# A change to a kernel

A Trainium2 kernel in raw Bass. Each change is traced through the code before it is run; then its result is given, and at the end why.

## The inputs

The reference program's inputs, by name, type and shape:

~~~text
x: float32 [32, 56, 128]
ctx_1024: float32 [32, 1500, 128]
L0_attn_w_qkv: float32 [384, 128]
L0_attn_w_proj: float32 [128, 128]
L0_attn_b_proj: float32 [128]
L0_xattn_wq: float32 [128, 128]
L0_xattn_wk: float32 [128, 128]
L0_xattn_wv: float32 [128, 128]
L0_xattn_w_proj: float32 [128, 128]
L0_xattn_b_proj: float32 [128]
L0_ffn_bn_gamma: float32 [128]
L0_ffn_bn_beta: float32 [128]
L0_ffn_w_q: float32 [2048, 128]
L0_ffn_keys_p: float32 [8, 32, 2, 128]
L0_ffn_down: float32 [8192, 128]
L0_ffn_up: float32 [8192, 128]
~~~

## The kernel

This version passes the check below. Parts that the changes do not touch are left out, as marked.

~~~python
import concourse.bass as bass
from concourse import mybir
from contextlib import ExitStack
F32 = mybir.dt.float32
F16 = mybir.dt.float16
U16 = mybir.dt.uint16
ALU = mybir.AluOpType
ACT = mybir.ActivationFunctionType
AX = mybir.AxisListType
B, T, C = 32, 56, 128
CTX = 1500
HEADS, HD = 16, 8
NH, NK, TOPK = 8, 32, 8
TP = 64
PAIRS = B // 2
AHEAD = 3
LOOPED = PAIRS - 2 * AHEAD
TOK = B * T
VW = 2 * HD + 2
ROWS = 125
NT = CTX // ROWS
# ... lines 22 to 28 stand in the diff
DUOS = TOK // (2 * TILE)
EXPERTS = NK * NK
U, V = 128, 8
HK = NH * TOPK
NCAND = 20
# ... lines 34 to 37 left out
PACK_A = [("wq", C), ("wqs", C), ("wk", C), ("wks", C), ("wv", C), ("wproj", C),
          ("xwq", C), ("xwk", C), ("xwv", C), ("xproj", C), ("ident", C), ("cos", 2 * TP), ("sin", 2 * TP),
          ("slot", 4), ("bias1", C), ("bias2", C), ("gamma", 1), ("beta", 1)]
PACK_B = [("keys", 2 * NH * NK), ("down", EXPERTS), ("up", EXPERTS)]
def columns(pack):
    at, out = 0, {}
    for name, n in pack:
        out[name] = (at, at + n)
        at += n
    return out, at
class Chain:
    def __init__(self, eng, sem):
        self.eng, self.sem, self.base, self.n = eng, sem, 0, 0
    def did(self, ins):
        ins.then_inc(self.sem, 1)
        self.n += 1
        return ins
    def wait(self, but=0):
        self.eng.wait_ge(self.sem, self.base + self.n - but)
    def wait_apart(self, stand, but=0):
        self.wait(but)
        self.eng.sem_inc(stand, 1)
    def enter(self, i, per_pass):
        self.start, self.per_pass = self.n, per_pass
        self.base = i * per_pass
# ... lines 63 to 69 stand in the diff
        def sb(name, shape, dt=F32):
            return stack.enter_context(nc.sbuf_tensor(name, shape, dt))
        def sem(name):
            return stack.enter_context(nc.semaphore(name))
        KA = sb("KA", [128, na])
# ... lines 75 to 80 left out
        XA = sb("XA", [128, 4 * PAIRS * C])
        def xpart(n):
            return XA[:, n * PAIRS * C:(n + 1) * PAIRS * C].rearrange("p (a c) -> p a c", c=C)
        x0 = xpart(0)
        fwq = XA[:, 0:2 * NH * C]
        xl2T = XA[:, PAIRS * C:2 * PAIRS * C]
        x1 = xpart(2)
        q2T = XA[:, 3 * PAIRS * C:4 * PAIRS * C]
        xn_ = sb("xn", [128, PAIRS, C])
        x2 = sb("x2", [128, PAIRS, C])
        x2T = sb("x2T", [128, TOK])
        xlT = sb("xlT", [128, TOK])
# ... lines 93 to 96 left out
        A2 = sb("A2", [128, C])
        Wvp = sb("Wvp", [128, C])
        Wsim = sb("Wsim", [128, 2 * NH * NK])
        CTXF = 2 * NT * C
        ARENA = RING * CTXF + 2 * CTXF + 2 * CTX + NT * 128 + 1536
        AR = sb("AR", [128, ARENA])
        used = [0]
        def take(n):
            at = used[0]
            used[0] += n
            assert used[0] <= ARENA, (used[0], ARENA)
            return AR[:, at:at + n]
        ring = [take(CTXF).rearrange("p (b t c) -> p b t c", b=2, t=NT) for _ in range(RING)]
        after_ring = used[0]
        ctxT = [take(2 * CTX).rearrange("p (b g m) -> p b g m", b=2, g=NG) for _ in range(2)]
        prob2 = [take(CTX) for _ in range(2)]
        prob2T = take(NT * 128).rearrange("p (t n) -> p t n", t=NT)
        q2 = [take(128) for _ in range(2)]
# ... lines 115 to 117 left out
        xc = [take(C) for _ in range(2)]
# ... lines 119 to 123 left out
        prob1 = [take(HEADS * TP).rearrange("p (h k) -> p h k", h=HEADS) for _ in range(2)]
        prob1T = take(HEADS // 2 * 128).rearrange("p (h n) -> p h n", n=128)
        vx = [take(2 * HEADS // 2 * VW).rearrange("p (b h d) -> p b h d", b=2, d=VW) for _ in range(2)]
        att = take(C)
        attT = take(C)
        used[0] = 0
        gelu = take(V * TOK).rearrange("p (v n) -> p v n", v=V)
        pick_u = take(U * TILE // 2).bitcast(F16).rearrange("p (n u) -> p n u", u=U)
# ... lines 132 to 141 left out
        xbn = sb("xbn", [128, 2, TILE])
        x2s = sb("x2s", [128, 2, TILE])
        val = sb("val", [128, 2, 2, NH, TOPK])
        idx = sb("idx", [128, 2, 2, NH, TOPK], U16)
        idf = sb("idf", [128, 2, 2, NH, TOPK])
        cand = sb("cand", [128, 2, NH, NCAND])
        cexp = sb("cexp", [128, NCAND, 2, NH])
        best = sb("best", [128, 2, NH, TOPK])
        pos = sb("pos", [128, 2, NH, TOPK], U16)
        hit = xn_[:, :, :].rearrange("p a c -> p (a c)")[:, 0:NCAND * HK].bitcast(F16).rearrange("p (c t k) -> p c t k", c=NCAND, t=2)
        ident16 = sb("ident16", [128, 128], F16)
# ... lines 153 to 169 stand in the diff
        Q_BANKS = (0, 0, 0, 7)
        T_BANKS = ((3, 4), (5, 6), (3, 4))
        T_BANKS_0 = ((1, 2),) * 3
# ... lines 173 to 179 stand in the diff
            "pads_in x_in0 x_in1 ka_in kb_in out_done ctx0 ctx1 ctx2 ctx3 "
            "dve pool apart apart_pool zeros_done folded fold_copied "
            "ln1_var ln1_std xc_ready xcT_psum xcT_ready qk_psum rope_ready rot_q_ready s1_half kx_ready bias_added "
# ... lines 183 to 189 stand in the diff
        block = stack.enter_context(nc.Block())
        @block.sync
        def _(sp):
            sp.sem_inc(s["out_done"], 16)
            rows_out = out.rearrange("b t c -> (b t) c")
            for b in range(2):
                sp.dma_start(x0[b * TP + T:(b + 1) * TP, :, :], zeros).then_inc(s["pads_in"], 16)
            rows_in = x.rearrange("(a b) t c -> b t a c", b=2)
            def load_rows(n):
                half = slice(n * PAIRS // 2, (n + 1) * PAIRS // 2)
                for b in range(2):
                    sp.dma_start(x0[b * TP:b * TP + T, half, :], rows_in[b, :, half, :]).then_inc(s[f"x_in{n}"], 16)
            load_rows(0)
            sp.dma_start(KA[:, :], pack_a).then_inc(s["ka_in"], 16)
            load_rows(1)
            sp.dma_start(KB[:, :], pack_b).then_inc(s["kb_in"], 16)
            def load(p, slot):
                src = ctx[bass.ds(2 * p, 2), :, :].rearrange("b (p t) c -> p b t c", t=NT)
                for a, z in ((0, SPREAD), (SPREAD, ROWS)):
# ... lines 209 to 229 stand in the diff
                             res[:, :, :]).then_inc(s["out_done"], 16)
            sp.wait_ge(s["out_done"], 16 * DUOS + 16)
        @block.gpsimd
        def _(pool):
            ch = Chain(pool, s["pool"])
            for n in range(2):
                ch.did(nc.gpsimd.memset(prob1[n][:, :, T:TP], 0.0))
                ch.did(nc.gpsimd.memset(vx[n], 0.0))
            ch.wait()
            for n in range(2):
                ch.did(nc.gpsimd.memset(vx[n][0:TP, :, :, 2 * HD:2 * HD + 1], 1.0))
            ch.wait()
            for n in range(2):
                ch.did(nc.gpsimd.memset(vx[n][TP:128, :, :, 2 * HD + 1:VW], 1.0))
            ch.wait()
            pool.sem_inc(s["zeros_done"], 1)
# ... lines 246 to 248 left out
            def rotate(p, par):
                pool.wait_ge(s["rope_ready"], p + 1)
                pool.sem_inc(s["apart_pool"], 1)
                nc.gpsimd.tensor_tensor(rot_q[par], rope[:, 0:128], rope[:, 256:384], ALU.add).then_inc(s["rot_q_ready"], 1)
                nc.gpsimd.tensor_tensor(x1[:, bass.ds(p, 1), :], x0[:, bass.ds(p, 1), :],
                                        wa("bias1").rearrange("p (o c) -> p o c", o=1), ALU.add).then_inc(s["bias_added"], 1)
            rotate(0, 0)
            rotate(1, 1)
# ... lines 257 to 279 stand in the diff
                ch.did(nc.gpsimd.tensor_scalar(idf[:, t, 0], idx[:, t, 0], float(NK), 0.0, ALU.mult, ALU.add))
                ch.did(nc.gpsimd.tensor_copy(idf[:, t, 1], idx[:, t, 1]))
                ch.wait()
                for a0, na_, nb_, at in SPANS:
                    ch.did(nc.gpsimd.tensor_tensor(
                        cexp[:, at:at + na_ * nb_, t, :].rearrange("p (a b) h -> p a b h", b=nb_),
                        idf[:, t, 0, :, a0:a0 + na_].rearrange("p h (a o) -> p a o h", o=1).to_broadcast([128, na_, nb_, NH]),
                        idf[:, t, 1, :, 0:nb_].rearrange("p h (o b) -> p o b h", o=1).to_broadcast([128, na_, nb_, NH]), ALU.add))
            def experts(i, t):
                if t == 0:
                    pool.wait_ge(s["cand_ready"], 2 * i + 2)
                ch.wait()
                pool.wait_ge(s["hit_ready"], 2 * i + (t + 1))
                h4 = hit[:, :, t, :].rearrange("p c (h k) -> p c h k", h=NH)
                nc.gpsimd.tensor_tensor(h4, h4, cexp[:, :, t, :].rearrange("p c (h o) -> p c h o", o=1).to_broadcast([128, NCAND, NH, TOPK]),
                                        ALU.mult).then_inc(s["expert_ready"], 1)
            def mix(i, gated):
                pool.wait_ge(s["mix_copied"], i + 1)
                pool.wait_ge(s["h_done"], (V // 2) * (i + 1))
                if gated:
                    pool.wait_ge(s["cand_ready"], 2 * i + 5)
                pool.sem_inc(s["apart_pool"], 1)
                for t in range(2):
                    nc.gpsimd.tensor_tensor(act_w[:, t], act_w[:, t], gelu[:, :, bass.ds(i * 2 * TILE + t * TILE, TILE)], ALU.mult).then_inc(s["mixed"], 1)
# ... lines 304 to 313 left out
            with pool.Fori(0, (DUOS - 3) // 2) as i:
                ch.enter(i, 24)
                for j in range(2):
                    duo(2 * i + (1 + j))
            ch.leave((DUOS - 3) // 2)
            duo(DUOS - 2)
            duo(DUOS - 1, False)
        def within(p):
            return not isinstance(p, int) or 0 <= p < PAIRS
        def after(p, n):
            return not isinstance(p, int) or p >= n
        def before(i, n):
            return not isinstance(i, int) or i + n < DUOS
        def at(p, n):
            return isinstance(p, int) and p == n
        def self_attention(eng, step, chain=None, per_pass=0):
            for p in range(-AHEAD, AHEAD):
                step(p, p % 2)
            with eng.Fori(0, LOOPED // 2) as i:
                if chain:
                    chain.enter(i, per_pass)
                for j in range(2):
                    step(2 * i + (AHEAD + j), (AHEAD + j) % 2)
            if chain:
                chain.leave(LOOPED // 2)
            for p in range(AHEAD + LOOPED, PAIRS + 2):
# ... lines 340 to 347 stand in the diff
                nc.scalar.activation(spare[:, n:n + 1], ident[:, 0:1], function)
            def first_deviations(n):
                half = slice(n * PAIRS // 2, (n + 1) * PAIRS // 2)
                act.wait_ge(s["ln1_var"], n + 1)
                nc.scalar.activation(rstd[:, half], veps[:, half], ACT.Sqrt).then_inc(s["ln1_std"], 1)
            first_deviations(0)
            act.sem_inc(s["res_ready"], 1)
# ... lines 355 to 361 left out
            def values(p, par):
# ... lines 363 to 365 left out
                for a in range(2):
                    r = slice(a * TP, (a + 1) * TP)
# ... lines 368 to 376 left out
            def step(p, par):
                if within(p - 1):
                    softmax(p - 1, 1 - par)
                if at(p, PAIRS - 1):
                    deviations(0, PAIRS - 4, 1)
                    act.wait_ge(s["folded"], 2)
                    for n, dst in enumerate((A2, Wvp)):
                        nc.scalar.activation(dst[:, :], bank(0, n * 128, n * 128 + 128), ACT.Copy).then_inc(s["fold_copied"], 1)
                if at(p, PAIRS):
                    ctx_copies(0, 0, (0,), T_BANKS_0)
                if within(p - 2):
                    att_copy(p - 2)
                if at(p, PAIRS):
                    rows_copy(0)
                if at(p, PAIRS + 1):
                    ctx_copies(0, 0, (1,), T_BANKS_0)
                    rows_copy(1)
                if within(p):
                    values(p, par)
                if within(p + 2):
                    row_copy(p + 2, par)
                if at(p, 1):
                    first_deviations(1)
                if within(p - 1):
                    prob_copy(p - 1)
                if at(p, PAIRS):
                    queries_copy(0)
# ... lines 404 to 409 left out
            def queries_copy(g):
                act.wait_ge(s["q2_psum"], g + 1)
                nc.scalar.activation(q2T[:, g * BANK:(g + 1) * BANK], bank(Q_BANKS[g]), ACT.Copy).then_inc(s["q2_copied"], 1)
            self_attention(act, step)
            def prob_copies(p):
                for g in (0, 2):
                    act.wait_ge(s["p2T_psum"], NG * p + (g + 1))
                    nc.scalar.activation(prob2T[0:ROWS, g * TG:(g + 1) * TG, :],
                                         bank(P_BANKS[g])[0:ROWS, :].rearrange("p (t n) -> p t n", t=TG),
                                         ACT.Copy).then_inc(s["p2T_a"], 1)
            def exps(p, par):
                act.wait_ge(s["m2_ready"], p + 1)
                nc.scalar.activation(prob2[par].rearrange("p (g m) -> p g m", g=NG), PS[:, 0:NG, 0:TG * ROWS], ACT.Exp,
                                     bias=nb2[:, 0:1], scale=0.25, accum_out=sum2[:, par:par + 1]).then_inc(s["p2_ready"], 1)
            def out_copy(p):
                act.wait_ge(s["o2T_psum"], p + 1)
                nc.scalar.activation(oT, bank(7, 128, 256), ACT.Copy).then_inc(s["oT_ready"], 1)
            queries_copy(1)
            ctx_copies(0, 0, (2,), T_BANKS_0)
            rows_copy(2)
            deviations(PAIRS - 4, PAIRS, 2)
            queries_copy(2)
            table_ahead(1, ACT.Exp)
            rows_copy(3)
# ... lines 434 to 451 stand in the diff
            table_ahead(0, ACT.Sqrt)
            prob_copies(15)
            def token_copies(n0, n1):
                for n in range(n0, n1):
                    normal, g, b = TURNS[n]
                    act.wait_ge(s["t_psum"], 4 + n + 1)
                    nc.scalar.activation((xlT if normal else x2T)[:, g * 448:(g + 1) * 448].rearrange("p (a t) -> p a t", t=T),
                                         bank(b).rearrange("p (a t) -> p a t", t=TP)[:, :, 0:T], ACT.Copy).then_inc(s["t_copied"], 1)
# ... lines 460 to 470 left out
            def normed(i, t):
                act.wait_ge(s["sim_psum"], 2 * i + (t + 1))
                nc.scalar.activation(xbn[:, t, :], xlT[:, bass.ds(i * 2 * TILE + t * TILE, TILE)], ACT.Identity,
# ... lines 474 to 479 left out
            def mix_copies(i):
                act.wait_ge(s["mix_psum"], i + 2)
                for b in range(4):
                    last = nc.scalar.activation(act_w[:, :, :, b * 32:(b + 1) * 32].rearrange("p t v n -> p (t v) n"),
                                                bank(b).rearrange("p (n w) -> p w n", w=2 * V), ACT.Copy, scale=1.0 / W_UP)
# ... lines 485 to 489 left out
            def residual(i):
                for t in range(2):
                    last = nc.scalar.activation(x2s[:, t, :], x2T[:, bass.ds(i * 2 * TILE + t * TILE, TILE)], ACT.Copy)
                last.then_inc(s["x2s_ready"], 1)
            def gelus(i):
                for r in range(V // 2):
                    act.wait_ge(s["h_psum"], (V // 2) * i + (r + 1))
# ... lines 497 to 502 left out
            def first_u(i):
                act.wait_ge(s["eu8_ready"], i + 1)
                nc.scalar.activation(pick_u[:, :, 0:V], eu8[:, :, :], ACT.Relu, scale=-1.0, bias=1.0).then_inc(s["first_u"], 1)
# ... lines 506 to 529 left out
            with act.Fori(0, (DUOS - 3) // 2) as i:
# ... lines 531 to 536 left out
        def _(dve):
            ch = Chain(dve, s["dve"])
            def aggregates(p0, p1):
                ch.wait()
                for p in range(p0, p1):
                    ch.did(nc.vector.bn_aggr(mv[:, p, :], stats[:, p, :]))
            def variances(done, p0=0, p1=PAIRS):
                ch.wait()
                nc.vector.tensor_scalar_add(veps[:, p0:p1], mv[:, p0:p1, 1], LN_EPS).then_inc(s[done], 1)
            def pair_stats(src, p):
                ch.did(nc.vector.bn_stats(stats[:, bass.ds(p, 1), :].rearrange("p o c -> p (o c)"), src[:, bass.ds(p, 1), :].rearrange("p o c -> p (o c)")))
            def inverse(p0, p1):
                ch.did(nc.vector.reciprocal(rstd[:, p0:p1], rstd[:, p0:p1]))
                ch.wait()
            def layer_norm(src, p0, p1):
                for p in range(p0, p1):
                    last = nc.vector.tensor_scalar(xn_[:, p, :], src[:, p, :], mv[:, p, 0:1], rstd[:, p:p + 1], ALU.subtract, ALU.mult)
                    if p % 4 == 3 or p == p1 - 1:
                        last.then_inc(s["ln_done"], 1)
# ... lines 556 to 563 stand in the diff
            def first_norm(n):
                a, z = n * PAIRS // 2, (n + 1) * PAIRS // 2
                dve.wait_ge(s[f"x_in{n}"], 32)
                for p in range(a, z):
                    ch.did(nc.vector.bn_stats(stats[:, p, :], x0[:, p, :]))
# ... lines 569 to 576 left out
            def normed(p, par):
                nc.vector.tensor_scalar(xc[par], x0[:, bass.ds(p, 1), :].rearrange("p o c -> p (o c)"), mv[:, bass.ds(p, 1), 0],
                                        rstd[:, bass.ds(p, 1)], ALU.subtract, ALU.mult).then_inc(s["xc_ready"], 1)
            def rotate(p, par):
# ... lines 581 to 589 left out
                ch.did(nc.vector.tensor_tensor(rot_k, rope[:, 128:256], rope[:, 384:512], ALU.add))
                ch.wait()
                nc.vector.tensor_tensor(kx[par], rot_k.rearrange("p (o n) -> p o n", o=1).to_broadcast([128, 4, 128]),
                                        wa("slot").rearrange("p (g o) -> p g o", o=1).to_broadcast([128, 4, 128]), ALU.mult).then_inc(s["kx_ready"], 1)
            def softmax(p, par):
                dve.wait_ge(s["s1_psum"], p + 1)
                S = PS[:, 1:3, :].rearrange("p b (h k) -> p (b h) k", k=TP)[:, :, 0:T]
                ch.did(nc.vector.tensor_reduce(neg1[:, :], S, AX.X, ALU.max, negate=True))
                ch.wait()
                nc.vector.tensor_tensor(prob1[par][:, :, 0:T], S, neg1[:, :].rearrange("p (h o) -> p h o", o=1).to_broadcast([128, HEADS, T]),
                                        ALU.add).then_inc(s["s1_read"], 1)
            def normalise1(p):
                dve.wait_ge(s["o1_psum"], p + 1)
                o = bank(6, 0, HEADS // 2 * VW).rearrange("p (h d) -> p h d", d=VW)
                ch.did(nc.vector.reciprocal(inv1[:, :].rearrange("p (h a) -> p h a", a=2), o[:, :, 2 * HD:VW]))
                ch.wait()
# ... lines 606 to 608 left out
            def residual1(p):
                dve.wait_ge(s["y1_psum"], p + 1)
                dve.wait_ge(s["bias_added"], p + 1)
                nc.vector.tensor_tensor(x1[:, bass.ds(p, 1), :], bank(7, 128, 256).rearrange("p (o n) -> p o n", o=1),
                                        x1[:, bass.ds(p, 1), :], ALU.add).then_inc(s["x1_done"], 1)
                dve.wait_ge(s["x1_done"], p + 1)
                pair_stats(x1, p)
            def step(p, par):
                if within(p - 2):
                    normalise1(p - 2)
                if within(p + 1):
                    rotate(p + 1, 1 - par)
                if within(p + 3):
                    normed(p + 3, 1 - par)
                if within(p):
                    softmax(p, par)
                if at(p, 0):
                    first_norm(1)
                if at(p, AHEAD - 1):
                    first_inverse(1)
                if at(p, PAIRS - 2):
                    aggregates(0, PAIRS - 4)
                    variances("ln_var", 0, PAIRS - 4)
                if at(p, PAIRS - 1):
                    dve.wait_ge(s["ln_std"], 1)
                    inverse(0, PAIRS - 4)
                    layer_norm(x1, 0, 4)
                if at(p, PAIRS) or at(p, PAIRS + 1):
                    ctx_copies(0, 0, (p - PAIRS,), T_BANKS_0)
                if within(p - 2):
                    residual1(p - 2)
                if at(p, PAIRS):
                    layer_norm(x1, 4, 8)
            self_attention(dve, step, ch, 2 * 4)
# ... lines 643 to 645 left out
            def maximum(p):
                dve.wait_ge(s["s2_psum"], p + 1)
                ch.did(nc.vector.tensor_reduce(max2[:, :], PS[:, 0:NG, 0:TG * ROWS], AX.XY, ALU.max))
                ch.wait()
                nc.vector.tensor_scalar_mul(nb2[:, :], max2[:, :], -0.25).then_inc(s["m2_ready"], 1)
            def prob_copy(p, par):
                dve.wait_ge(s["p2_ready"], p + 1)
                nc.vector.reciprocal(inv2[:, par:par + 1], sum2[:, par:par + 1]).then_inc(s["dve"], 1)
                ch.n += 1
                dve.wait_ge(s["p2T_psum"], NG * p + 2)
                nc.vector.tensor_copy(prob2T[0:ROWS, TG:2 * TG, :],
                                      bank(P_BANKS[1])[0:ROWS, :].rearrange("p (t n) -> p t n", t=TG)).then_inc(s["p2T_d"], 1)
            def residual(p, par):
                dve.wait_ge(s["y2_psum"], p + 1)
                nc.vector.tensor_tensor(x2[:, bass.ds(p, 1), :], bank(7, 256, 384).rearrange("p (o n) -> p o n", o=1),
                                        x1[:, bass.ds(p, 1), :], ALU.add).then_inc(s["x2_done"], 1)
                dve.wait_ge(s["x2_done"], p + 2)
                pair_stats(x2, p)
            def normalise(p, par):
                dve.wait_ge(s["o2_psum"], p + 1)
                nc.vector.tensor_scalar(o2, bank(7, 0, 128), inv2[:, par:par + 1], None, ALU.mult).then_inc(s["o2_ready"], 1)
            ctx_copies(0, 0, (2,), T_BANKS_0)
# ... lines 668 to 671 left out
            ch.did(nc.vector.tensor_tensor(x1, x1, wa("bias2").rearrange("p (o c) -> p o c", o=1).to_broadcast([128, PAIRS, C]), ALU.add))
            ch.wait()
            dve.sem_inc(s["x2_done"], 1)
            maximum(0)
            ctx_copies(1, 1)
            prob_copy(0, 0)
            maximum(1)
            def step(p, par):
                normalise(p - 1, 1 - par)
                ctx_copies(p + 1, 1 - par)
# ... lines 682 to 693 stand in the diff
            dve.wait_ge(s["ln_std"], 3)
            inverse(0, PAIRS - 4)
            normalise(14, 0)
            layer_norm(x2, 0, 8)
            residual(14, 0)
# ... lines 699 to 701 left out
            def token_stats(g):
                dve.wait_ge(s["t_copied"], 4 + TURNS.index((1, g, g)) + 1)
                ch.did(nc.vector.bn_stats(bst[:, g, :], xlT[:, g * 448:(g + 1) * 448]))
# ... lines 705 to 714 left out
            ch.wait()
            ch.did(nc.vector.bn_aggr(bmv[:, :], bst[:, :, :].rearrange("p a b -> p (a b)")))
            ch.wait()
            nc.vector.tensor_scalar_add(bsc[:, 0:1], bmv[:, 1:2], BN_EPS).then_inc(s["bn_var"], 1)
            dve.wait_ge(s["bn_std"], 1)
            ch.did(nc.vector.reciprocal(bsc[:, 0:1], bsc[:, 1:2]))
            ch.wait()
            ch.did(nc.vector.tensor_tensor(bsc[:, 2:3], bsc[:, 0:1], wa("gamma"), ALU.mult))
            ch.wait()
            ch.did(nc.vector.tensor_tensor(bsc[:, 0:1], bmv[:, 0:1], bsc[:, 2:3], ALU.mult))
            ch.wait()
            nc.vector.tensor_tensor(bsc[:, 3:4], wa("beta"), bsc[:, 0:1], ALU.subtract).then_inc(s["bn_ready"], 1)
            dve.sem_inc(s["sim_read"], 2)
            def best_keys(i, t):
# ... lines 729 to 732 left out
                dve.sem_inc(s["apart"], 1)
                v_t, i_t = val[:, t], idx[:, t]
                sim = bank(4 + t).rearrange("p (a h k) -> p a h k", a=2, h=NH)
                def places(a, h0, h1):
                    for h in range(h0, h1):
                        ch.did(nc.vector.max_index(i_t[:, a, h, :], v_t[:, a, h, :], sim[:, a, h, :]))
# ... lines 739 to 743 left out
                ch.wait(but=2)
# ... lines 745 to 754 left out
                ch.wait(but=2 * NH - 2)
                dve.wait_ge(s["cand_ready"], 2 * i + (t + 1))
                dve.sem_inc(s["apart"], 1)
                for h in range(NH):
                    ch.did(nc.vector.max(best[:, t, h, :], cand[:, t, h, :]))
                ch.wait(but=NH)
                dve.sem_inc(s["sim_read"], 1)
                dve.sem_inc(s["index_ready"], 1)
                for half in range(2):
                    ch.wait_apart(s["apart"], but=NH // 2)
                    if half:
                        dve.sem_inc(s["best_ready"], 1)
                    for h in range(half * NH // 2, (half + 1) * NH // 2):
                        ch.did(nc.vector.max_index(pos[:, t, h, :], best[:, t, h, :], cand[:, t, h, :]))
            def mark(i, t, but=0):
                ch.wait(but)
                if after(i, 1):
                    dve.wait_ge(s["ew_psum"], i)
                nc.vector.tensor_tensor(
                    hit[:, :, t, :], pos[:, t].rearrange("p (o h) k -> p o (h k)", o=1).to_broadcast([128, NCAND, HK]),
                    iota_c[:, :, :], ALU.is_equal).then_inc(s["hit_ready"], 1)
# ... lines 776 to 780 left out
            def picks(i):
                dve.wait_ge(s["mix_psum"], i + 1)
                ch.wait()
                dve.sem_inc(s["ew_read"], 1)
                ch.did(nc.vector.tensor_tensor(pick_v[:, :, :], ev[:, :].rearrange("p (o n) -> p o n", o=1).to_broadcast([128, V, TILE]),
                                               iota_v[:, :, :], ALU.is_equal))
                nc.vector.tensor_tensor(eu8[:, :, :], eu[:, :].rearrange("p (n o) -> p n o", o=1).to_broadcast([128, TILE, V]),
                                        iota_u[:, :].rearrange("p (o v) -> p o v", o=1).to_broadcast([128, TILE, V]), ALU.bitwise_xor).then_inc(s["eu8_ready"], 1)
                ch.wait()
# ... lines 790 to 800 left out
            dve.wait_ge(s["iota_done"], 1)
# ... lines 802 to 815 left out
            dve.wait_ge(s["h_done"], (V // 2) * DUOS)
            for b in range(4):
# ... lines 818 to 825 left out
                if b == 2:
                    ch.wait()
        @block.tensor
        def _(pe):
            mm = nc.tensor.matmul
            one = dict(start=True, stop=True)
# ... lines 832 to 857 left out
            def scores1(p, par, half):
# ... lines 859 to 865 left out
                for b in range(2):
                    for g in (half, half + 2):
                        r = slice(32 * g, 32 * g + 32)
                        o = PS[b * TP:(b + 1) * TP, 1 + g // 2, (g % 2) * 256:(g % 2) * 256 + 256].rearrange("p (h k) -> p h k", k=TP)[:, :, 0:T]
                        last = mm(o, rot_q[par][r, b * TP:(b + 1) * TP], kx[par][r, :, b * TP:b * TP + T], **one)
# ... lines 871 to 874 left out
            def project1(p):
                pe.wait_ge(s["attT_ready"], p + 1)
                mm(bank(7, 128, 256), attT, wa("wproj"), **one).then_inc(s["y1_psum"], 1)
# ... lines 878 to 884 left out
            def products1(p, par):
                pe.wait_ge(s["xcT_ready"], min(p + 4, PAIRS) if isinstance(p, int) else p + 4)
                pe.wait_ge(s["vx_ready"], 2 * p + 2)
                for h in range(HEADS // 2):
                    if h % 4 == 0:
                        pe.wait_ge(s["p1T_ready"], 2 * p + (1 + h // 4))
                    for b in range(2):
                        last = mm(bank(6, h * VW, (h + 1) * VW)[b * TP:(b + 1) * TP, :],
                                  prob1T[:, h, b * TP:(b + 1) * TP], vx[par][:, b, h, :], **one)
                last.then_inc(s["o1_psum"], 1)
            def arrived(slot, use):
                pe.wait_ge(s[f"ctx{slot}"], 32 * use)
            def fold_projections():
                pe.wait_ge(s["rope_ready"], PAIRS)
                mm(bank(0, 0, 128), wa("xwq"), wa("xwk"), **one).then_inc(s["folded"], 1)
                mm(bank(0, 128, 256), wa("xwv"), wa("xproj"), **one).then_inc(s["folded"], 1)
            def fold_keys(n0, n1):
                pe.wait_ge(s["kb_in"], 32)
                for n in range(n0, n1):
# ... lines 904 to 910 stand in the diff
                            if g:
                                pe.wait_ge(s["cT_d" if b == 0 else "cT_a"], g)
                        for k in range(TG):
                            last = nc.tensor.transpose(bank(banks[g][b], k * ROWS, (k + 1) * ROWS), ring[slot][0:ROWS, b, g * TG + k, :],
                                                       ident[0:ROWS, 0:ROWS])
                        last.then_inc(s[f"cT_psum{b}"], 1)
# ... lines 917 to 925 left out
            def queries(g):
# ... lines 927 to 929 left out
                elif g < 3:
# ... lines 931 to 933 left out
                mm(bank(Q_BANKS[g]), A2[:, :], xl2T[:, g * BANK:(g + 1) * BANK], **one).then_inc(s["q2_psum"], 1)
            def step(p, par):
                if at(p, PAIRS - 1):
                    fold_projections()
                if at(p, PAIRS):
                    arrived(0, 1)
                    pe.wait_ge(s["s1_read"], PAIRS)
                    ctx_transposes(0, 0, (0,), T_BANKS_0)
                if within(p + 1):
                    projections(p + 1, 1 - par)
                if within(p):
                    scores1(p, par, 0)
                if within(p - 2):
                    turn1(p - 2)
                if within(p + 2):
                    turn_rows(p + 2, par)
                if within(p):
                    scores1(p, par, 1)
                if at(p, PAIRS):
                    turn_four(0)
                if at(p, PAIRS + 1):
                    ctx_transposes(0, 0, (1,), T_BANKS_0)
                    turn_four(1)
                if within(p - 2):
                    project1(p - 2)
                if within(p - 1):
                    prob_transposes(p - 1, 1 - par)
                if within(p + 1):
                    values(p + 1, 1 - par)
                if within(p - 1):
                    products1(p - 1, 1 - par)
# ... lines 965 to 980 stand in the diff
                for g in range(NG):
                    for k in range(TG):
                        t = g * TG + k
                        last = nc.tensor.transpose(bank(P_BANKS[g], k * 128, k * 128 + 128)[0:ROWS, :],
                                                   prob2[par][:, t * ROWS:(t + 1) * ROWS], ident)
                    last.then_inc(s["p2T_psum"], 1)
                for g in range(NG):
                    if g == 1:
                        pe.wait_ge(s["p2T_d"], p + 1)
                    else:
                        pe.wait_ge(s["p2T_a"], 2 * p + (1 if g == 0 else 2))
                    for t in range(g * TG, (g + 1) * TG):
                        for b in range(2):
                            last = mm(bank(7, 0, 128)[b * TP:(b + 1) * TP, :], prob2T[0:ROWS, t, b * TP:(b + 1) * TP],
                                      ring[slot][0:ROWS, b, t, :], start=t == 0, stop=t == NT - 1)
                last.then_inc(s["o2_psum"], 1)
            def turn(p):
                pe.wait_ge(s["o2_ready"], p + 1)
                nc.tensor.transpose(bank(7, 128, 256), o2, ident).then_inc(s["o2T_psum"], 1)
            def project(p):
                pe.wait_ge(s["oT_ready"], p + 1)
                mm(bank(7, 256, 384), oT, Wvp[:, :], **one).then_inc(s["y2_psum"], 1)
            queries(1)
            ctx_transposes(0, 0, (2,), T_BANKS_0)
# ... lines 1005 to 1007 left out
            pe.wait_ge(s["cT_d"], NG)
            pe.wait_ge(s["cT_a"], NG)
            scores(0, 0)
            turn_four(3)
# ... lines 1012 to 1036 stand in the diff
            products(15, 1, 3)
            def token_turns(n0, n1):
                for n in range(n0, n1):
                    normal, g, b = TURNS[n]
                    if normal:
                        pe.wait_ge(s["ln_done"], 4 + g + 1)
                    elif g == 3:
                        pe.wait_ge(s["x2_done"], PAIRS + 1)
# ... lines 1045 to 1053 left out
            pe.wait_ge(s["x2_done"], PAIRS + 1)
# ... lines 1055 to 1060 left out
            pe.sem_inc(s["mix_psum"], 1)
            pe.sem_inc(s["sim_psum"], 2)
            def hidden(i):
                for r in range(V // 2):
                    if r == 0:
                        pe.wait_ge(s["ew_read"], i + 1)
                    elif r == 1:
                        pe.wait_ge(s["res_ready"], i + 1)
                    else:
                        pe.wait_ge(s["h_done"], (V // 2) * i + (r - 1))
                    for k in range(2):
                        v = 2 * r + k
                        last = mm(bank(6 + r % 2, k * 256, k * 256 + 256), wb("down")[:, v * U:(v + 1) * U],
                                  xlT[:, bass.ds(i * 2 * TILE, 2 * TILE)], **one)
                    last.then_inc(s["h_psum"], 1)
            def key_scores(i, t):
                pe.wait_ge(s["xbn_ready"], 2 * i + (t + 1))
                pe.wait_ge(s["sim_read"], 2 * i + (t + 1))
                mm(bank(4 + t), xbn[:, t, :], Wsim[:, :], **one).then_inc(s["sim_psum"], 1)
            def weight_transpose(i):
                pe.wait_ge(s["weight_ready"], 2 * i + 2)
                if after(i, 1):
                    pe.wait_ge(s["h_done"], (V // 2) * i - 1)
# ... lines 1084 to 1102 left out
            def gather(i):
                pe.wait_ge(s["x2s_ready"], i + 1)
                pe.wait_ge(s["h_done"], (V // 2) * (i + 1))
# ... lines 1106 to 1128 left out
            with pe.Fori(0, (DUOS - 3) // 2) as i:
# ... lines 1130 to 1134 left out
def constants():
    import numpy as np
    p = np.arange(128)
    inv = (1.0 / 10000.0 ** (np.arange(0, HD, 2, dtype=np.float32) / np.float32(HD))).astype(np.float32)
    ang = np.arange(T, dtype=np.float32)[None, :] * inv[(p % HD) // 2][:, None]
    cos = np.zeros((128, 2, TP), np.float32)
    sin = np.zeros((128, 2, TP), np.float32)
    cos[:, :, :T] = np.cos(ang)[:, None, :]
    sin[:, :, :T] = np.where(p % 2 == 0, -1.0, 1.0)[:, None, None] * np.sin(ang)[:, None, :]
    four = np.arange(4)
    return {
        "ident": np.eye(128, dtype=np.float32),
        "cos": cos.reshape(128, 2 * TP).astype(np.float32), "sin": sin.reshape(128, 2 * TP).astype(np.float32),
        "slot": ((p // HD % 4)[:, None] == four).astype(np.float32),
    }
def kernel(**inputs):
    import numpy as np
    import concourse.bacc as bacc
    from concourse.bass_utils import run_bass_kernel_spmd
    a = {k: np.asarray(v) for k, v in inputs.items()}
    qkv = a["L0_attn_w_qkv"]
    swapped = qkv.reshape(3 * C // 2, 2, C)[:, ::-1].reshape(3 * C, C)
    row = lambda b: np.broadcast_to(b[None, :], (128, C))
    cols = {
        "wq": qkv[:C].T, "wqs": swapped[:C].T, "wk": qkv[C:2 * C].T, "wks": swapped[C:2 * C].T,
        "wv": qkv[2 * C:].reshape(HEADS // 2, 2, HD, C).transpose(1, 0, 2, 3).reshape(C, C).T,
# ... lines 1161 to 1163 left out
        "gamma": a["L0_ffn_bn_gamma"][:, None], "beta": a["L0_ffn_bn_beta"][:, None],
        "keys": a["L0_ffn_keys_p"].transpose(3, 2, 0, 1).reshape(C, -1),
        "down": a["L0_ffn_down"][:EXPERTS].reshape(U, V, C).transpose(2, 1, 0).reshape(C, -1),
        "up": a["L0_ffn_up"][:EXPERTS].reshape(U, V * C),
        **constants(),
# ... lines 1169 to 1176 stand in the diff
    }
    nc = bacc.Bacc("TRN2", target_bir_lowering=False, num_devices=1)
    args = [nc.dram_tensor(n, v.shape, mybir.dt.from_np(v.dtype), kind="ExternalInput").ap() for n, v in arrays.items()]
    out = nc.dram_tensor("out", (B, T, C), F32, kind="ExternalOutput").ap()
    decoder_block(nc, *args, out)
    r = run_bass_kernel_spmd(nc, [arrays], core_ids=[0])
    return r.results[0]["out"]
~~~

## The check

Each version is built for the chip and then run in the instruction-level simulator with its race detector on. The run must end, and the outputs must be finite and agree with the reference within bounds. A version can fail by a data race, a semaphore race, a deadlock, NaN or inf, wrong values, a read of memory that it has not written, or a refusal by the build. The simulator fills memory that was never written with NaN and refuses most reads of bytes that still belong to an earlier tile.

## Change 1, to the kernel above

~~~diff
--- before.py
+++ after.py
@@ -22,7 +22,8 @@
 BANK = 512
 TG = 4
 NG = NT // TG
-TURNED = NG - 1
+EARLY = range(1, 7)
+BY_PE = [[0, 1, 2]] + [[0] if p in EARLY else [0, 1] for p in range(1, B // 2)]
 SPREAD = 112
 RING = 4
 TILE = 128
@@ -63,7 +64,7 @@
     def leave(self, passes):
         assert self.n - self.start == self.per_pass, (self.n - self.start, self.per_pass)
         self.n, self.base = self.start + self.per_pass * passes, 0
-def decoder_block(nc, x, zeros, ctx, ctx_t, pack_a, pack_b, pack_q, out):
+def decoder_block(nc, x, zeros, ctx, ctx_t, ctx_e, pack_a, pack_b, pack_q, out):
     ca, na = columns(PACK_A)
     cb, nb = columns(PACK_B)
     with ExitStack() as stack:
@@ -153,17 +154,22 @@
         weight = sb("weight", [128, 2, HK])
         eT = sb("eT", [128, TILE], U16)
         eu = sb("eu", [128, TILE], U16)
-        eu8 = sb("eu8", [128, TILE, V], U16)
         ev = sb("ev", [128, TILE], U16)
         w_hi = sb("w_hi", [128, TILE], F16)
         w_lo = sb("w_lo", [128, TILE], F16)
-        pick_v = sb("pick_v", [128, V, TILE], F16)
-        b_hi = sb("b_hi", [128, 2 * V, TILE], F16)
-        b_lo = sb("b_lo", [128, 2 * V, TILE], F16)
+        pick_v_eu8 = sb("pick_v_eu8", [128, V * TILE])
+        pick_v = pick_v_eu8[:, 0:V * TILE // 2].bitcast(F16).rearrange("p (v n) -> p v n", v=V)
+        eu8 = pick_v_eu8[:, V * TILE // 2:V * TILE].bitcast(U16).rearrange("p (n v) -> p n v", v=V)
+        b_parts = [sb(n, [128, V * TILE]) for n in ("b_hi", "b_lo")]
+        b_hi, b_lo = (x[:, :].bitcast(F16).rearrange("p (w n) -> p w n", w=2 * V) for x in b_parts)
         act_w = x2[:, :, :].rearrange("p a c -> p (a c)").rearrange("p (t v n) -> p t v n", t=2, v=V)
-        iota_v = sb("iota_v", [128, V, TILE], U16)
+        iotas = sb("iotas", [128, V * TILE // 2 + NCAND * HK // 2])
+        iota_v = iotas[:, 0:V * TILE // 2].bitcast(U16).rearrange("p (v n) -> p v n", v=V)
         iota_u = sb("iota_u", [128, V], U16)
-        iota_c = sb("iota_c", [128, NCAND, HK], U16)
+        iota_c = iotas[:, V * TILE // 2:V * TILE // 2 + NCAND * HK // 2].bitcast(U16).rearrange("p (c k) -> p c k", c=NCAND)
+        early = [x[:, 0:2 * TG * ROWS].rearrange("p (b m) -> p b m", b=2) for x in (xlT, x2T, *b_parts, pick_v_eu8, iotas)]
+        def context(p, par, b, g):
+            return early[EARLY.index(p)][:, b, :] if p in EARLY and g == 1 else ctxT[par][:, b, g, :]
         res = sb("res", [128, 2, C])
         PS = stack.enter_context(nc.psum_tensor("PS", [128, 8, BANK], F32))
         X_BANK = 5
@@ -173,7 +179,7 @@
         P_BANKS = (5, 6, 3)
         TURNS = ((1, 0, 0), (1, 1, 1), (1, 2, 2), (0, 0, 4), (0, 1, 5), (0, 2, 6), (1, 3, 3), (0, 3, 0))
         def turned(p, g):
-            return g + 1 if isinstance(p, int) and p == 0 else TURNED * p + (NG - TURNED + g + 1)
+            return sum(len(x) for x in BY_PE[:p]) + BY_PE[p].index(g) + 1
         def bank(n, a=0, b=BANK):
             return PS[:, n, a:b]
         s = {n: sem(n) for n in (
@@ -183,7 +189,7 @@
             "s1_psum s1_read v_psum vx_ready p1_ready p1T_psum p1T_ready o1_psum att_ready attT_psum attT_ready "
             "y1_psum x1_done "
             "ln_var ln_std ln_done t_psum t_copied q2_psum q2_copied q2_ready "
-            "cT_psum0 cT_psum1 cT_a cT_d cT_in0 cT_in1 s2_psum m2_ready p2_ready p2T_psum p2T_a p2T_d o2_psum o2_ready o2T_psum oT_ready y2_psum x2_done "
+            "cT_psum0 cT_psum1 cT_a cT_d cT_in0 cT_in1 early_in s2_psum m2_ready p2_ready p2T_psum p2T_a p2T_d o2_psum o2_ready o2T_psum oT_ready y2_psum x2_done "
             "bn_var bn_std bn_ready h_psum h_done iota_done "
             "xbn_ready sim_psum sim_read best_ready weight_ready index_ready hit_ready cand_ready expert_ready "
             "x2s_ready ew_psum ew_copied ew_read eu8_ready first_u picks mix_psum bank_spread mix_copied mixed out_psum res_ready").split()}
@@ -209,21 +215,20 @@
                     sp.dma_start(ring[slot][a:z], src[a:z]).then_inc(s[f"ctx{slot}"], 16)
             for p in range(RING):
                 load(p, p)
+            for n in range(len(EARLY)):
+                sp.dma_start(early[n], ctx_e[n:n + 1, :, :].rearrange("o c (b m) -> c (o b) m", b=2)).then_inc(s["early_in"], 16)
             sp.wait_ge(s["bias_added"], PAIRS)
             sp.dma_start(fwq, pack_q).then_inc(s["kb_in"], 16)
             def load_turned(p, par):
                 sp.dma_start(ctxT[par][:, :, NG - 1, :], ctx_t[bass.ds(p, 1), :, :].rearrange("o c (b m) -> c (o b) m", b=2)).then_inc(s[f"cT_in{par}"], 16)
             sp.wait_ge(s["x1_done"], PAIRS)
             load_turned(1, 1)
-            with sp.Fori(0, PAIRS // RING - 1) as i:
-                for j in range(RING):
-                    sp.wait_ge(s["s2_psum"], i * RING + (j + 1))
-                    load_turned(i * RING + (j + 2), j % 2)
-                    sp.wait_ge(s["o2_psum"], i * RING + (j + 1))
-                    load((i + 1) * RING + j, j)
-            for p in range(PAIRS - RING + 2, PAIRS):
-                sp.wait_ge(s["s2_psum"], p - 1)
-                load_turned(p, p % 2)
+            for p in range(PAIRS - 2):
+                sp.wait_ge(s["s2_psum"], p + 1)
+                load_turned(p + 2, p % 2)
+                if p + RING < PAIRS:
+                    sp.wait_ge(s["o2_psum"], p + 1)
+                    load(p + RING, p % RING)
             with sp.Fori(0, DUOS) as i:
                 sp.wait_ge(s["res_ready"], i + 2)
                 sp.dma_start(rows_out[bass.ds(i * 2 * TILE, 2 * TILE), :].rearrange("(t p) c -> p t c", p=TILE),
@@ -257,23 +262,23 @@
             with pool.Fori(1, PAIRS // 2) as i:
                 for j in range(2):
                     rotate(2 * i + j, j)
-            ch.did(nc.gpsimd.memset(b_hi[:, :, :], 0.0))
-            ch.did(nc.gpsimd.memset(b_lo[:, :, :], 0.0))
-            ch.did(nc.gpsimd.iota(iota_v[:, :, :], pattern=[[1, V], [0, TILE]], base=0, channel_multiplier=0))
             ch.did(nc.gpsimd.iota(iota_u[:, :], pattern=[[1, V]], base=0, channel_multiplier=0))
-            ch.did(nc.gpsimd.iota(iota_c[:, :, :], pattern=[[1, NCAND], [0, HK]], base=0, channel_multiplier=0))
             ch.did(nc.gpsimd.tensor_copy(ident16[:, :], ident))
-            ch.wait()
-            pool.sem_inc(s["iota_done"], 1)
             pool.wait_ge(s["q2_copied"], 1)
             for p in range(2):
                 nc.gpsimd.tensor_copy(q2[p], q2T[:, p * 128:(p + 1) * 128]).then_inc(s["q2_ready"], 1)
             pool.wait_ge(s["q2_copied"], 4)
-            with pool.Fori(0, PAIRS // 2 - 1) as i:
-                for j in range(2):
-                    pool.wait_ge(s["s2_psum"], 2 * i + (j + 1))
-                    pool.sem_inc(s["apart_pool"], 1)
-                    nc.gpsimd.tensor_copy(q2[j], q2T[:, bass.ds((2 * i + 2 + j) * 128, 128)]).then_inc(s["q2_ready"], 1)
+            for p in range(2, PAIRS):
+                pool.wait_ge(s["s2_psum"], p - 1)
+                pool.sem_inc(s["apart_pool"], 1)
+                nc.gpsimd.tensor_copy(q2[p % 2], q2T[:, p * 128:(p + 1) * 128]).then_inc(s["q2_ready"], 1)
+                if p == EARLY[-1] + 2:
+                    ch.did(nc.gpsimd.memset(b_hi[:, :, :], 0.0))
+                    ch.did(nc.gpsimd.memset(b_lo[:, :, :], 0.0))
+                    ch.did(nc.gpsimd.iota(iota_v[:, :, :], pattern=[[1, V], [0, TILE]], base=0, channel_multiplier=0))
+                    ch.did(nc.gpsimd.iota(iota_c[:, :, :], pattern=[[1, NCAND], [0, HK]], base=0, channel_multiplier=0))
+                    ch.wait()
+                    pool.sem_inc(s["iota_done"], 1)
             def numbers(i, t):
                 pool.wait_ge(s["index_ready"], 2 * i + (t + 1))
                 pool.sem_inc(s["apart_pool"], 1)
@@ -340,8 +345,8 @@
                 step(p, p % 2)
         @block.scalar
         def _(act):
-            def ctx_copies(p, par, groups=range(TURNED), banks=T_BANKS):
-                for g in groups:
+            def ctx_copies(p, par, groups=None, banks=T_BANKS):
+                for g in groups or BY_PE[p]:
                     act.wait_ge(s["cT_psum1"], turned(p, g))
                     nc.scalar.activation(ctxT[par][:, 1, g, :], bank(banks[g][1], 0, TG * ROWS), ACT.Copy).then_inc(s["cT_a"], 1)
             def table_ahead(n, function):
@@ -434,18 +439,16 @@
             ctx_copies(1, 1, (0,))
             queries_copy(3)
             exps(0, 0)
-            ctx_copies(1, 1, (1,))
             prob_copies(0)
             exps(1, 1)
             def step(p, par):
                 out_copy(p - 1)
-                ctx_copies(p + 1, 1 - par)
+                if p + 1 < PAIRS:
+                    ctx_copies(p + 1, 1 - par)
                 prob_copies(p)
                 exps(p + 1, 1 - par)
-            with act.Fori(0, 3) as i:
-                for j in range(4):
-                    step(4 * i + (j + 1), (j + 1) % 2)
-            step(13, 1)
+            for p in range(1, 14):
+                step(p, p % 2)
             deviations(0, PAIRS - 4, 3)
             step(14, 0)
             out_copy(14)
@@ -556,8 +559,8 @@
                     else:
                         last.then_inc(s["dve"], 1)
                         ch.n += 1
-            def ctx_copies(p, par, groups=range(TURNED), banks=T_BANKS):
-                for g in groups:
+            def ctx_copies(p, par, groups=None, banks=T_BANKS):
+                for g in groups or BY_PE[p]:
                     dve.wait_ge(s["cT_psum0"], turned(p, g))
                     nc.vector.tensor_copy(ctxT[par][:, 0, g, :], bank(banks[g][0], 0, TG * ROWS)).then_inc(s["cT_d"], 1)
             dve.wait_ge(s["pads_in"], 32)
@@ -682,12 +685,8 @@
                 residual(p - 1, 1 - par)
                 prob_copy(p, par)
                 maximum(p + 1)
-            with dve.Fori(0, 3) as i:
-                ch.enter(i, 4 * 3)
-                for j in range(4):
-                    step(4 * i + (j + 1), (j + 1) % 2)
-            ch.leave(3)
-            step(13, 1)
+            for p in range(1, 14):
+                step(p, p % 2)
             aggregates(0, PAIRS - 4)
             variances("ln_var", 0, PAIRS - 4)
             step(14, 0)
@@ -904,7 +903,7 @@
                     last = mm(bank(7, n * NK, (n + 1) * NK), fwq[:, n * C:(n + 1) * C], wb("keys")[:, n * NK:(n + 1) * NK], **one)
                 if n1 == 2 * NH:
                     last.then_inc(s["folded"], 1)
-            def ctx_transposes(p, slot, groups=range(TURNED), banks=T_BANKS):
+            def ctx_transposes(p, slot, groups, banks=T_BANKS):
                 for g in groups:
                     for b in range(2):
                         if banks is T_BANKS_0:
@@ -965,16 +964,18 @@
                 if at(p, PAIRS):
                     queries(0)
             self_attention(pe, step)
-            def scores(p, par, use=0):
+            def scores(p, par):
                 pe.wait_ge(s["q2_ready"], p + 1)
                 for g in range(NG):
-                    if g < TURNED or at(p, 0):
+                    if g in BY_PE[p]:
                         pe.wait_ge(s["cT_d"], turned(p, g))
                         pe.wait_ge(s["cT_a"], turned(p, g))
+                    elif g == 1:
+                        pe.wait_ge(s["early_in"], 16 * len(EARLY))
                     else:
-                        pe.wait_ge(s[f"cT_in{par}"], 16 * use)
+                        pe.wait_ge(s[f"cT_in{par}"], 16 * ((p + 1) // 2))
                     for b in range(2):
-                        last = mm(PS[b * TP:(b + 1) * TP, g, 0:TG * ROWS], q2[par][:, b * TP:(b + 1) * TP], ctxT[par][:, b, g, :], **one)
+                        last = mm(PS[b * TP:(b + 1) * TP, g, 0:TG * ROWS], q2[par][:, b * TP:(b + 1) * TP], context(p, par, b, g), **one)
                 last.then_inc(s["s2_psum"], 1)
             def products(p, par, slot):
                 pe.wait_ge(s["p2_ready"], p + 1)
@@ -1012,25 +1013,21 @@
             arrived(1, 1)
             ctx_transposes(1, 1, (0,))
             queries(3)
-            ctx_transposes(1, 1, (1,))
             pe.wait_ge(s["p2_ready"], 1)
-            scores(1, 1, 1)
+            scores(1, 1)
             pe.wait_ge(s["q2_copied"], 4)
             products(0, 0, 0)
-            def step(p, par, slot, use, use_t):
-                arrived((slot + 1) % RING, use)
+            def step(p, par, slot):
+                arrived((slot + 1) % RING, (p + 1) // RING + 1)
                 ctx_transposes(p + 1, (slot + 1) % RING, (0,))
                 turn(p - 1)
-                ctx_transposes(p + 1, (slot + 1) % RING, (1,))
+                ctx_transposes(p + 1, (slot + 1) % RING, BY_PE[p + 1][1:])
                 project(p - 1)
-                scores(p + 1, 1 - par, use_t)
+                scores(p + 1, 1 - par)
                 pe.wait_ge(s["x2_done"], p + 1)
                 products(p, par, slot)
-            with pe.Fori(0, 3) as i:
-                for j in range(4):
-                    step(4 * i + (j + 1), (j + 1) % 2, (j + 1) % RING, i + (1 + (j + 2) // RING), 2 * i + (1 + (j + 1) // 2))
-            step(13, 1, 1, 4, 7)
-            step(14, 0, 2, 4, 8)
+            for p in range(1, PAIRS - 1):
+                step(p, p % 2, p % RING)
             turn(14)
             project(14)
             pe.wait_ge(s["x2_done"], PAIRS)
@@ -1169,8 +1166,10 @@
     }
     arrays = {
         "x": np.ascontiguousarray(a["x"]), "zeros": np.zeros((TP - T, PAIRS, C), np.float32), "ctx": np.ascontiguousarray(a["ctx_1024"]),
-        "ctx_t": np.ascontiguousarray(a["ctx_1024"].reshape(PAIRS, 2, ROWS, NT, C)[:, :, :, TURNED * TG:]
+        "ctx_t": np.ascontiguousarray(a["ctx_1024"].reshape(PAIRS, 2, ROWS, NT, C)[:, :, :, 2 * TG:]
                                       .transpose(0, 4, 1, 3, 2).reshape(PAIRS, C, 2 * TG * ROWS)),
+        "ctx_e": np.ascontiguousarray(a["ctx_1024"].reshape(PAIRS, 2, ROWS, NT, C)[EARLY[0]:EARLY[-1] + 1, :, :, TG:2 * TG]
+                                      .transpose(0, 4, 1, 3, 2).reshape(len(EARLY), C, 2 * TG * ROWS)),
         "pack_a": np.ascontiguousarray(np.concatenate([cols[n] for n, _ in PACK_A], axis=1)),
         "pack_b": np.ascontiguousarray(np.concatenate([cols[n] for n, _ in PACK_B], axis=1)),
         "pack_q": np.ascontiguousarray(a["L0_ffn_w_q"].reshape(2 * NH, C, C).transpose(1, 0, 2).reshape(C, -1)),
~~~

### Trace

1. Hunks in order.
 - Constants: `TURNED` goes; `EARLY = range(1, 7)` and `BY_PE` (pair 0: three groups; pairs 1–6: `[0]`; pairs 7–15: `[0, 1]`) arrive. `decoder_block` gains `ctx_e`.
 - Buffers: `pick_v`/`eu8` become views of `pick_v_eu8`, `b_hi`/`b_lo` views of float32 tensors, `iota_v`/`iota_c` views of `iotas`. Six `early` views cover `xlT, x2T, b_hi, b_lo, pick_v_eu8, iotas`; `context()` selects between them and `ctxT`.
 - `turned` becomes a sum; semaphore `early_in` is added.
 - SP: six early loads; the reload loop is unrolled.
 - Pool: memsets and two iotas move into an unrolled q2 loop at p = 8.
 - ACT, DVE, PE: group-1 transposes and copies drop out for pairs 1–6; loops are unrolled; `scores` computes its own counts.
 - Host: `ctx_t` slice spelled `2 * TG`, new `ctx_e`.

2. Sizes. `early` takes 2·4·125 = 1000 float32 columns. `xlT` and `x2T` have TOK = 1792, `b_parts` and `pick_v_eu8` have 1024, `iotas` has 512 + 640 = 1152. All fit. F16 `b_hi`: 2048 elements = 16·128. `pick_v`: 512 words give 1024 = 8·128; `eu8` likewise. `iota_c`: 640 words give 1280 = 20·64. Old bytes of the six small tensors were 2048+2048+4096+4096+2048+2560 = 16896; the new ones are 4096+4096+4096+4608 = 16896. No growth.

3. Host data. `ctx_e` is `[1:7]` pairs with t in 4..7, transposed to (pair, c, b, t, row), so 6 × 128 × 1000. The PE path writes `bank(..., k * ROWS, ...)` for t = 4g + k, also t-major then row. The layouts agree, and the DMA's `"o c (b m) -> c (o b) m"` gives [128, 2, 500], matching `early[n]`. The dict order x, zeros, ctx, ctx_t, ctx_e, pack_a matches the parameters.

4. Transposes and their counts. Pair 0 yields `cT_psum` 1..3. `turned(1,0)` = 3+0+1 = 4, matched by `ctx_transposes(1, 1, (0,))`. Pairs 2..6 give 5..9; pair 7 gives 10 and 11; pair 15 gives 26 and 27. PE issues `(0,)` and then `BY_PE[p + 1][1:]`, empty up to p+1 = 6 and `[1]` from 7. ACT and DVE take `groups or BY_PE[p]`; a tuple such as `(0,)` is truthy, so explicit groups survive. DVE lacks ACT's `p + 1 < PAIRS` guard, but its last step is 14, which indexes 15. All callers pass integers now.

5. Does `scores` wait on the right load? Pair 1 needs `cT_in1` ≥ 16·1, pair 2 `cT_in0` ≥ 16, pair 3 `cT_in1` ≥ 32, pair 14 `cT_in0` ≥ 112 (evens 2..14, seven loads), pair 15 `cT_in1` ≥ 128 (odds 1..15, eight). Each later load of one parity is issued after `s2_psum` reached p+1, meaning the scores that waited on the earlier one are done, so no two loads are in flight on one of these semaphores. `early_in` is shared by six DMAs, yet the wait is for all 96; no partial count is used, and a partial count is what the Trainium skill's page DMA: Bandwidth & Descriptors warns of where DMAs in flight share one semaphore.

6. SP unroll. For p = 0..11 the order is wait s2 p+1, turned load p+2, wait o2 p+1, ring load p+4; then p = 12, 13 give turned loads 14 and 15. The old loop ran 3·4 trips in that order and then p = 14, 15 with wait p−1. Identical. PE's `arrived((slot+1) % RING, (p+1)//RING + 1)`: p = 1 gives slot 2 use 1; p = 3 gives slot 0 use 2; p = 14 gives slot 3 use 4. These match loads 2, 4 and 15.

7. Lifetime of the early bytes, start. The DMAs go out with no wait. Does anyone use the six regions before the cross-attention scores? The printed writers are: `xlT`/`x2T` by `token_copies` after `prob_copies(15)`; `b_hi`/`b_lo`, `iota_v`, `iota_c` by Pool, now at p = 8; `pick_v` and `eu8` by `picks`, in the last phase. `queries` reads `xl2T`, a part of `XA`, not `xlT`. Lines 93–96 and some helpers are left out; no printed line shows an earlier use.

8. Lifetime, end. Pool at p = 8 first passes `pool.wait_ge(s["s2_psum"], p - 1)`, that is 7. Scores 0..6 make exactly seven increments, and the seventh comes from the last matmul of pair 6, which is the last reader of `early[5]`. The TensorE page says matmuls complete in program order, so all of pairs 1–6 are read. An index lower by one would have lost `iotas`; it is not so. The DMA writes are ordered before the memsets through PE's `early_in` wait. `xlT` and `pick_v_eu8` are overwritten much later, behind `t_psum` and `mix_psum`.

9. Moved setup. `iota_u` and `ident16` no longer have their own `ch.wait()`, but the wait at p = 8 counts them too, and `iota_done` rises only after it. DVE's `wait_ge(s["iota_done"], 1)` stands in the later phase. Pool's total for `ch.n` is unchanged, so its 24-per-pass loop is undisturbed. q2 copy p still waits p−1, so `q2[p % 2]` is free after scores(p−2).

10. PSUM banks. With group 1 dropped for pairs 1–6, banks 5 and 6 hold only prob transposes there. Could bank 3, shared by group 0 and `P_BANKS[2]`, be overwritten while read? `scores(p+1)` waits both copies of group 0 before `products(p)` writes bank 3, and `products` waits `p2T_a` at 2p+2 before the next transposes. At pair 7, banks 5 and 6 are rewritten by group 1 after `products(5)` waited `p2T_a` and `p2T_d`; the scores of pair 7 then wait copies 10 and 11 before `products(6)` touches them.

11. Did a removed copy also guard banks 0–2? `scores(p+1)` needs exps(p) done. `project(p-1)` waits `oT_ready` ≥ p, and ACT performs out_copy(p−1) after exps(p) in its strict FIFO. That chain remains. In the prologue, `p2_ready` ≥ 1 precedes `scores(1, 1)` explicitly.

12. Could the engines wait in a ring? Early step p: PE transposes group 0, then turn(p−1) awaits DVE's normalise. ACT out_copy follows, then ACT and DVE copy group 0; PE projects and scores, and writes prob transposes once DVE's residual is done; DVE's prob_copy and maximum follow, ACT's prob_copies and exps too. Pool's memsets delay q2 for pair 9 but wait on nothing further. The order closes without a cycle.

13. DVE's chain: the loop's `enter`/`leave` vanish, base is 0 after the self-attention loop, and each step adds three counts straight through, so waits are plain totals.

14. Weighing: nothing found breaks. The riskiest new access is the Pool memset and iota over bytes that held early contexts; `pool.wait_ge(s["s2_psum"], p - 1)` at p = 8 closes it. What remains open is an unseen early use of `xlT` or `x2T`. The expectation is a pass.

Verdict before the run: it passes the check (chance of passing: 88 in 100).

### Result

The version passed the check. It also gave the right result on a Trainium2 chip.

## Why change 1 passed

A near version failed with a semaphore race:

~~~text
SemaphoreRace: PE (I-3774) waits for semaphore $155 early_in >= 16, which can be met by SP (I-69) (incremented it to 16) and also by SP (I-74) (incremented it to 96): on hardware the wait may pass after either.
~~~

From that version to this one:

~~~diff
--- before.py
+++ after.py
@@ -972,5 +972,5 @@
                         pe.wait_ge(s["cT_a"], turned(p, g))
                     elif g == 1:
-                        pe.wait_ge(s["early_in"], 16 * (EARLY.index(p) + 1))
+                        pe.wait_ge(s["early_in"], 16 * len(EARLY))
                     else:
                         pe.wait_ge(s[f"cT_in{par}"], 16 * ((p + 1) // 2))
~~~

The easiest place to break is the shared count for the early loads. SP issues six `early[n]` loads back to back, each ending `.then_inc(s["early_in"], 16)`, with no wait between them. The Trainium skill's page on DMA bandwidth and descriptors states the rule: a DMA's engines finish independently, so when several DMAs in flight share one semaphore, a partial count does not tell whose data has landed.

Here `scores` waits `16 * len(EARLY)`, which is 96, the sum of all six loads. Only every increment together can meet it, so every early view is full before pair 1 reads the first.

The near version waited `16 * (EARLY.index(p) + 1)`, which is 16 for pair 1. Its message names that: PE (I-3774) waits for `early_in >= 16`, and SP (I-69), which took it to 16, or SP (I-74), which took it to 96, can meet it. On a chip such a wait could pass with part of `early[0]` still missing (not run).

The other end of the lifetime is closed by `pool.wait_ge(s["s2_psum"], p - 1)` at p = 8. It needs 7, so `scores` of pairs 0 to 6 have finished before Pool overwrites `b_hi`, `b_lo`, `iota_v` and `iota_c`.

The trace in hindsight. The forecast was right. Step 5 decided it: six DMAs share `early_in` and the wait is for all 96, with no partial count. That is the exact difference from the near version. Step 8 closes the reuse of the bytes with seven increments, which recounts correctly. Its last matmul of pair 6 is a group 2 matmul that reads `ctxT`; `early[5]` is last read by the group 1 matmuls just before it, which program order covers.

Step 12 is false in "wait on nothing further": the same block holds `ch.wait()`, a wait on Pool's own chain before q2 for pair 9. It depends only on Pool's own instructions, so no cycle follows.

Step 7 rested on left-out lines for an earlier use of `xlT` or `x2T`; the passing run settles that for the checker, and the correct run on a chip found no fault there.

To carry over. When several unordered DMA loads are put on one semaphore, check that each wait on it asks for the full sum of the loads issued, save those ordered after the wait or after the increments it counts, not for the share of the load it needs.
